# Attention output stage retimed to run two chunks behind, with normalisation split into a factor step and a gating step

A Trainium2 kernel in raw Bass, reviewed for correctness before it was run.

## The reference

~~~python
import numpy as np
import jax
import jax.numpy as jnp
def _softmax(x, axis=-1):
    return jax.nn.softmax(x, axis=axis)
def _gelu(x):
    return jax.nn.gelu(x, approximate=True)
def _silu(x):
    return jax.nn.silu(x)
def _sigmoid(x):
    return jax.nn.sigmoid(x)
def _layernorm(x, axis=-1, eps=1e-05):
    m = jnp.mean(x, axis=axis, keepdims=True)
    v = jnp.var(x, axis=axis, keepdims=True)
    return (x - m) / jnp.sqrt(v + eps)
def _scatter_add(tgt, idx, src, axis=0):
    return tgt.at[idx].add(src)
def _segment_sum(src, seg, n):
    return jax.ops.segment_sum(src, seg, n)
kernel_name = 'mk_seq_postln_d1_jaxref_r4_fd8ac3'
def setup_inputs(seed: int=0):
    np.random.seed(seed)
    _w = jnp.asarray
    def _L0_attn_setup():
        import jax, jax.numpy as jnp
        import numpy as np
        B, T, D = (1, 512, 512)
        H, DK, DV, M = (16, 64, 128, 64)
        KEY_DIM, VALUE_DIM = (H * DK, H * DV)
        EPS = 1e-05
        CLAMP_MIN, CLAMP_MAX = (-32.0, 32.0)
        XAVIER_GAIN = 2.0 ** (-2.5)
        def _chunk_abc(q, k, v, s):
            scale = q.shape[-1] ** (-0.5)
            z = jax.lax.cumlogsumexp(s, axis=2)
            g = jnp.exp(jnp.concatenate([z[:, :, :1], z[:, :, :-1]], axis=2) - z)
            p = jnp.exp(s - z)
            tfirst = lambda x: jnp.moveaxis(x, 2, 0)
            qT, kT, vT, pT, gT = map(tfirst, (q * scale, k, v, p, g))
            b, h = (q.shape[0], q.shape[1])
            hk0 = jnp.zeros((b, h, q.shape[-1], s.shape[-1]), q.dtype)
            def step_k(hk, x):
                q_t, k_t, p_t, g_t = x
                hk = hk * g_t[:, :, None, :] + k_t[..., None] * p_t[:, :, None, :]
                return (hk, jnp.einsum('bhk,bhkm->bhm', q_t, hk))
            _, okT = jax.lax.scan(step_k, hk0, (qT, kT, pT, gT))
            pvT = jax.nn.softmax(okT, axis=-1)
            hv0 = jnp.zeros((b, h, s.shape[-1], v.shape[-1]), q.dtype)
            def step_v(hv, x):
                pv_t, v_t, p_t, g_t = x
                hv = hv * g_t[..., None] + p_t[..., None] * v_t[:, :, None, :]
                return (hv, jnp.einsum('bhm,bhmv->bhv', pv_t, hv))
            _, ovT = jax.lax.scan(step_v, hv0, (pvT, vT, pT, gT))
            return jnp.moveaxis(ovT, 0, 2)
        key = jax.random.key(seed)
        ks = jax.random.split(key, 8)
        def w(k, fan_in, fan_out):
            std = XAVIER_GAIN * np.sqrt(2.0 / (fan_in + fan_out))
            return jax.random.normal(k, (fan_in, fan_out), jnp.float32) * std
        return {'hidden_states': jax.random.normal(ks[0], (B, T, D), jnp.float32), 'Wq': w(ks[1], D, KEY_DIM), 'Wk': w(ks[2], D, KEY_DIM), 'Wv': w(ks[3], D, VALUE_DIM), 'Wg': w(ks[4], D, VALUE_DIM), 'Ws': w(ks[5], D, H * M), 'Wo': w(ks[6], VALUE_DIM, D), 'g_norm_weight': jnp.ones((DV,), jnp.float32)}
    _L0_attn_in = _L0_attn_setup()
    def _L0_ffn_setup():
        import jax, jax.numpy as jnp
        import numpy as np
        B, S, D, H = (4, 512, 512, 2048)
        def fwht(x):
            orig_shape = x.shape
            n = orig_shape[-1]
            x = x.reshape(-1, n)
            h = 1
            while h < n:
                xb = x.reshape(-1, n // (2 * h), 2, h)
                a = xb[:, :, 0, :]
                b = xb[:, :, 1, :]
                x = jnp.stack([a + b, a - b], axis=2).reshape(-1, n)
                h *= 2
            scale = jnp.asarray(1.0 / np.sqrt(n), dtype=x.dtype)
            return (x * scale).reshape(orig_shape)
        key = jax.random.key(seed)
        kx, k1, k2, k3 = jax.random.split(key, 4)
        x = jax.random.normal(kx, (B, S, D), dtype=jnp.float32)
        W1 = jax.random.normal(k1, (H, D), dtype=jnp.float32) * (1.0 / np.sqrt(D))
        W2 = jax.random.normal(k2, (D, H), dtype=jnp.float32) * (1.0 / np.sqrt(H))
        W3 = jax.random.normal(k3, (H, D), dtype=jnp.float32) * (1.0 / np.sqrt(D))
        return {'x': x, 'W1': W1, 'W2': W2, 'W3': W3}
    _L0_ffn_in = _L0_ffn_setup()
    _d = {'L0_attn_hidden_states': _L0_attn_in['hidden_states'], 'L0_attn_Wq': _L0_attn_in['Wq'], 'L0_attn_Wk': _L0_attn_in['Wk'], 'L0_attn_Wv': _L0_attn_in['Wv'], 'L0_attn_Wg': _L0_attn_in['Wg'], 'L0_attn_Ws': _L0_attn_in['Ws'], 'L0_attn_Wo': _L0_attn_in['Wo'], 'L0_attn_g_norm_weight': _L0_attn_in['g_norm_weight'], 'L0_ffn_W1': _L0_ffn_in['W1'], 'L0_ffn_W2': _L0_ffn_in['W2'], 'L0_ffn_W3': _L0_ffn_in['W3']}
    _x0 = _d['L0_attn_hidden_states']
    _d['L0_attn_hidden_states'] = jax.random.normal(jax.random.fold_in(jax.random.key(seed), 1), (2, 2048, 512), dtype=_x0.dtype)
    del _x0
    return _d
def reference(L0_attn_hidden_states, L0_attn_Wq, L0_attn_Wk, L0_attn_Wv, L0_attn_Wg, L0_attn_Ws, L0_attn_Wo, L0_attn_g_norm_weight, L0_ffn_W1, L0_ffn_W2, L0_ffn_W3):
    def _L0_attn_ref(hidden_states, Wq, Wk, Wv, Wg, Ws, Wo, g_norm_weight):
        import jax, jax.numpy as jnp
        import numpy as np
        B, T, D = (1, 512, 512)
        H, DK, DV, M = (16, 64, 128, 64)
        KEY_DIM, VALUE_DIM = (H * DK, H * DV)
        EPS = 1e-05
        CLAMP_MIN, CLAMP_MAX = (-32.0, 32.0)
        XAVIER_GAIN = 2.0 ** (-2.5)
        def _chunk_abc(q, k, v, s):
            scale = q.shape[-1] ** (-0.5)
            z = jax.lax.cumlogsumexp(s, axis=2)
            g = jnp.exp(jnp.concatenate([z[:, :, :1], z[:, :, :-1]], axis=2) - z)
            p = jnp.exp(s - z)
            tfirst = lambda x: jnp.moveaxis(x, 2, 0)
            qT, kT, vT, pT, gT = map(tfirst, (q * scale, k, v, p, g))
            b, h = (q.shape[0], q.shape[1])
            hk0 = jnp.zeros((b, h, q.shape[-1], s.shape[-1]), q.dtype)
            def step_k(hk, x):
                q_t, k_t, p_t, g_t = x
                hk = hk * g_t[:, :, None, :] + k_t[..., None] * p_t[:, :, None, :]
                return (hk, jnp.einsum('bhk,bhkm->bhm', q_t, hk))
            _, okT = jax.lax.scan(step_k, hk0, (qT, kT, pT, gT))
            pvT = jax.nn.softmax(okT, axis=-1)
            hv0 = jnp.zeros((b, h, s.shape[-1], v.shape[-1]), q.dtype)
            def step_v(hv, x):
                pv_t, v_t, p_t, g_t = x
                hv = hv * g_t[..., None] + p_t[..., None] * v_t[:, :, None, :]
                return (hv, jnp.einsum('bhm,bhmv->bhv', pv_t, hv))
            _, ovT = jax.lax.scan(step_v, hv0, (pvT, vT, pT, gT))
            return jnp.moveaxis(ovT, 0, 2)
        b, t, _ = hidden_states.shape
        to_heads = lambda x, d: jnp.transpose(x.reshape(b, t, H, d), (0, 2, 1, 3))
        q = to_heads(hidden_states @ Wq, DK)
        k = to_heads(hidden_states @ Wk, DK)
        v = to_heads(hidden_states @ Wv, DV)
        s = jnp.clip(to_heads(hidden_states @ Ws, M), CLAMP_MIN, CLAMP_MAX)
        o = jnp.transpose(_chunk_abc(q, k, v, s), (0, 2, 1, 3))
        g = (hidden_states @ Wg).reshape(b, t, H, DV)
        o = o * jax.lax.rsqrt(jnp.mean(jnp.square(o), axis=-1, keepdims=True) + EPS) * g_norm_weight
        o = o * (g * jax.nn.sigmoid(g))
        return o.reshape(b, t, VALUE_DIM) @ Wo
    def _L0_ffn_ref(x, W1, W2, W3):
        import jax, jax.numpy as jnp
        import numpy as np
        B, S, D, H = (4, 512, 512, 2048)
        def fwht(x):
            orig_shape = x.shape
            n = orig_shape[-1]
            x = x.reshape(-1, n)
            h = 1
            while h < n:
                xb = x.reshape(-1, n // (2 * h), 2, h)
                a = xb[:, :, 0, :]
                b = xb[:, :, 1, :]
                x = jnp.stack([a + b, a - b], axis=2).reshape(-1, n)
                h *= 2
            scale = jnp.asarray(1.0 / np.sqrt(n), dtype=x.dtype)
            return (x * scale).reshape(orig_shape)
        up_gate = jnp.einsum('bsd,hd->bsh', x, W1)
        up_lin = jnp.einsum('bsd,hd->bsh', x, W3)
        hidden = jax.nn.silu(up_gate) * up_lin
        hidden = fwht(hidden)
        out = jnp.einsum('bsh,dh->bsd', hidden, W2)
        return out
    x = L0_attn_hidden_states
    x = _layernorm(x + _L0_attn_ref(x, L0_attn_Wq, L0_attn_Wk, L0_attn_Wv, L0_attn_Wg, L0_attn_Ws, L0_attn_Wo, L0_attn_g_norm_weight), axis=-1)
    x = _layernorm(x + _L0_ffn_ref(x, L0_ffn_W1, L0_ffn_W2, L0_ffn_W3), axis=-1)
    return x
_drawn_inputs = setup_inputs
def setup_inputs(seed=0):
    import zlib
    import numpy as np
    out = dict(_drawn_inputs(seed))
    spreads = {'L0_attn_g_norm_weight': (1.0, 0.6)}
    factors = {'L0_attn_Wq': 8.0,
     'L0_attn_Wk': 8.0,
     'L0_attn_Wv': 5.125,
     'L0_attn_Wg': 5.15,
     'L0_attn_Ws': 8.0,
     'L0_attn_Wo': 5.149}
    for name, (base, spread) in spreads.items():
        noise = np.random.default_rng([zlib.crc32(name.encode()), seed]).standard_normal(out[name].shape)
        drawn = base * np.exp(spread * noise) if base else spread * noise
        out[name] = jnp.asarray(drawn.astype(out[name].dtype))
    for name, factor in factors.items():
        out[name] = (out[name] * factor).astype(out[name].dtype)
    return out
~~~

## The kernel before

This version passed the check below.

Parts that the change does not touch are left out, as marked.

~~~python
from contextlib import ExitStack
import numpy as np
import concourse.bass as bass
from concourse import mybir
ALU = mybir.AluOpType
ACT = mybir.ActivationFunctionType
AX_X = mybir.AxisListType.X
F32 = mybir.dt.float32
F32R = mybir.dt.float32r
P = 128
B, T, D = 2, 2048, 512
H, DK, DV, M = 16, 64, 128, 64
FF = 2048
EPS = 1e-5
CLAMP = 32.0
KT = D // P
HG = 4
NG = H // HG
PAIRS = HG // 2
ST = 2 * P
NB = T // ST
NCH = B * T // P
NST = B * T // ST
QC, KC, SC, VC, GC = 0, HG * DK, 2 * HG * DK, 2 * HG * DK + HG * M, 2 * HG * DK + HG * M + HG * DV
WC = GC + HG * DV
WTILES = KT * WC // 512
OTILES = HG
STAGED = WTILES + OTILES + 2 * NST
HT = 4
NHG = FF // (HT * P)
TT = 4
NFS = B * T // (TT * P)
NTILE = B * T // P
RING = 4
ONE = 1
FSTAGED = 3 * HT + TT
# ... lines 37 to 43 left out
NEWTON = 1 + 3 * 3
# ... lines 45 to 54 left out
def hadamard_of_w2(nc, consts, w2t, w2f):
    A = FF // P
    scale = float(np.float32(1.0 / np.sqrt(FF))) * 0.5
    NS = 4
    STEPS = (1, 2, 4, 8)
    with ExitStack() as ctx:
        sb = lambda n, s, d=F32: ctx.enter_context(nc.sbuf_tensor(n, s, d))
        sem = lambda n: ctx.enter_context(nc.semaphore(n))
# ... lines 63 to 65 left out
        bank = [ctx.enter_context(nc.psum_tensor(f"hbank{j}", [P, 4, P], F32)) for j in range(4)]
# ... lines 67 to 121 left out
def attention(nc, consts, x_tok, xt, wt, wo, gw, yacc):
    with ExitStack() as ctx:
        sb = lambda n, s, d=F32: ctx.enter_context(nc.sbuf_tensor(n, s, d))
        ps = lambda n, s: ctx.enter_context(nc.psum_tensor(n, s, F32))
        sem = lambda n: ctx.enter_context(nc.semaphore(n))
# ... lines 127 to 129 left out
        w_hi, w_lo = sb("w_hi", [P, KT, WC], F32R), sb("w_lo", [P, KT, WC], F32R)
        wo_hi, wo_lo = sb("wo_hi", [P, HG, D], F32R), sb("wo_lo", [P, HG, D], F32R)
        w_hi_flat = w_hi[:, :, :].rearrange("p k c -> p (k c)")
        w_lo_flat = w_lo[:, :, :].rearrange("p k c -> p (k c)")
# ... lines 134 to 142 left out
        k_tok, e_tok = ke[:, 0], ke[:, 1]
        rz = sb("rz", [P, HG, M])
        v_tok = sb("v_tok", [P, HG, DV])
        gate = sb("gate", [P, HG * DV])
        qk = sb("qk", [P, 2, PAIRS, P])
        ep = sb("ep", [P, 2, PAIRS, P])
        sm = sb("sm", [P, HG, M])
        pv = sb("pv", [P, HG, M])
        pvT = sb("pvT", [P, PAIRS, P])
        hk = [sb(f"hk{b}", [P, PAIRS, 2 * M]) for b in range(B)]
        hv = [sb(f"hv{b}", [P, PAIRS, 2 * DV]) for b in range(B)]
        ow = sb("ow", [P, HG, DV])
        oT_hi, oT_lo = sb("oT_hi", [P, HG * P], F32R), sb("oT_lo", [P, HG * P], F32R)
        row_max, row_sum, row_rcp = sb("row_max", [P, HG]), sb("row_sum", [P, HG]), sb("row_rcp", [P, HG])
        ssq, t1, t2, t3, fac = (sb(n, [P, HG]) for n in ("ssq", "t1", "t2", "t3", "fac"))
        bk_v = ps("bk_v", [P, 512])
        bk_g = ps("bk_g", [P, 512])
        bk_ab = [ps(f"bk_ab{e}", [P, 2, PAIRS, P]) for e in range(2)]
        bk_ok = ps("bk_ok", [P, 512])
        bk_ov = ps("bk_ov", [P, HG, DV])
        bk_t = ps("bk_t", [P, 512])
        bk_u = ps("bk_u", [P, 512])
# ... lines 165 to 170 left out
        q_ready, k_ready = sem("q_ready"), sem("k_ready")
        ke_done, ke_ready = sem("ke_done"), sem("ke_ready")
        qk_done, qk_ready = sem("qk_done"), sem("qk_ready")
        rz_done, rz_ready = sem("rz_done"), sem("rz_ready")
        v_done, v_ready = sem("v_done"), sem("v_ready")
        ok_done, okz_ready, max_ready, sub_ready = sem("ok_done"), sem("okz_ready"), sem("max_ready"), sem("sub_ready")
        exp_ready, sum_ready, pv_ready = sem("exp_ready"), sem("sum_ready"), sem("pv_ready")
# ... lines 178 to 183 left out
        t1_ready, t2_ready, t3_ready, fac_ready = sem("t1_ready"), sem("t2_ready"), sem("t3_ready"), sem("fac_ready")
        ow_ready = sem("ow_ready")
        hv_done, hv_ready = sem("hv_done"), sem("hv_ready")
        oT_done, oT_hi_ready, oT_lo_ready = sem("oT_done"), sem("oT_hi_ready"), sem("oT_lo_ready")
        y_done, y_added = sem("y_done"), sem("y_added")
        zeroed, newton = sem("zeroed"), sem("newton")
        def steps(eng, one_step):
            one_step(0)
            with eng.Fori(1, NB - 1) as i:
                one_step(i)
            one_step(NB - 1)
        def chunk(g, i, r):
            return NCH * g + 4 * i + (r + 1)
        def super_(g, i, b):
            return NST * g + 2 * i + (b + 1)
# ... lines 199 to 202 left out
        def _(sp):
            sp.dma_start(cst[:, :, :], consts[:, 0:2 * P].rearrange("p (a c) -> p a c", a=2)).then_inc(cst_in, 16)
            sp.dma_start(gwc[:, :], gw).then_inc(cst_in, 16)
            with sp.Fori(0, NG) as g:
                for w in range(WTILES + OTILES):
                    sp.wait_ge(st_lo, ONE + STAGED * g + max(w - 1, 0))
                    src = wt[g, w] if w < WTILES else wo[g, w - WTILES]
                    sp.dma_start(stage[w % 2][:, :], src).then_inc(staged[w % 2], 16)
                with sp.Fori(0, NB) as i:
                    for b in range(B):
                        for half in range(2):
# ... lines 214 to 216 left out
        def _(pool):
# ... lines 218 to 226 left out
            with pool.Fori(0, NG) as g:
                pool.wait_ge(st_lo, ONE + STAGED * g + (WTILES + OTILES))
                x_low(g, 0, 0)
                def one_step(i):
                    x_low(g, i, 1)
                    if not (isinstance(i, int) and i == NB - 1):
                        x_low(g, i + 1, 0)
                steps(pool, one_step)
        @block.scalar
        def _(act):
# ... lines 237 to 253 left out
            def square_o(g, i, r):
                act.wait_ge(ov_done, chunk(g, i, r))
                act.activation(ow[:, :, :], bk_ov[:, :, :], ACT.Square).then_inc(sq_ready, 1)
            def o_high(g, i, r):
                act.wait_ge(oT_done, chunk(g, i, r))
                act.activation(oT_hi[:, :], bk_t[:, :], ACT.Copy).then_inc(oT_hi_ready, 1)
            with act.Fori(0, NG) as g:
                for w in range(WTILES + OTILES):
                    act.wait_ge(staged[w % 2], (STAGED // 2 * g + (w // 2 + 1)) * 16)
                    if w == 0:
                        act.wait_ge(g_done, ONE + NCH * g)
                    if w < WTILES:
                        act.activation(w_hi_flat[:, 512 * w:512 * w + 512], stage[w % 2][:, :], ACT.Copy)\
                            .then_inc(st_hi, 1)
                    else:
                        if w == WTILES:
                            act.wait_ge(y_done, ONE + NCH * g)
                        act.activation(wo_hi[:, w - WTILES, :], stage[w % 2][:, :], ACT.Copy,
                                       scale=gwc[:, 0:1]).then_inc(st_hi, 1)
                x_high(g, 0, 0)
                exp_s(g, 0, 0)
                q_copy(g, 0, 0)
                k_copy(g, 0, 0)
                def one_step(i):
                    start = isinstance(i, int) and i == 0
                    end = isinstance(i, int) and i == NB - 1
                    for r in range(4):
                        b = r // 2
                        n = chunk(g, i, r)
                        nxt = (i, 1) if r < 2 else (i + 1, 0)
                        if not (start and r == 0):
                            square_o(g, i, r - 1)
                        if r % 2 == 0 and not (end and r == 2):
                            act.wait_ge(g_done, ONE + n - 1)
                            x_high(g, *nxt)
                        act.wait_ge(ke_done, n)
                        act.activation(ke[:, :, :, :], bk_t[:, :].rearrange("p (a c t) -> p a c t", a=2, c=2),
                                       ACT.Copy).then_inc(ke_ready, 1)
                        act.wait_ge(rz_done, n)
                        act.activation(rz[:, :, :], bk_u[:, 0:HG * M].rearrange("p (h m) -> p h m", h=HG),
                                       ACT.Copy).then_inc(rz_ready, 1)
                        act.wait_ge(v_done, n)
                        act.activation(v_tok[:, :, :], bk_v[:, :].rearrange("p (h v) -> p h v", h=HG),
                                       ACT.Copy).then_inc(v_ready, 1)
                        act.wait_ge(sub_ready, n)
                        act.activation(sm[:, :, :], sm[:, :, :], ACT.Exp, scale=DK ** -0.5).then_inc(exp_ready, 1)
                        if not (start and r == 0):
                            o_high(g, i, r - 1)
                        act.wait_ge(g_done, ONE + n)
                        act.activation(gate[:, :], bk_g[:, :], ACT.Tanh, scale=0.5).then_inc(tanh_ready, 1)
                        act.wait_ge(pvT_done, n)
                        act.activation(pvT[:, :, :], bk_ok[:, 256:512].rearrange("p (a t) -> p a t", a=PAIRS),
                                       ACT.Copy).then_inc(pvT_ready, 1)
                        if not (end and r >= 2):
                            if r % 2 == 0:
                                exp_s(g, *nxt)
                            else:
                                q_copy(g, *nxt)
                                k_copy(g, *nxt)
                steps(act, one_step)
                square_o(g, NB - 1, 3)
                o_high(g, NB - 1, 3)
        @block.vector
        def _(dve):
            dve.wait_ge(cst_in, 32)
            dve.wait_ge(x_in, 64)
            def clip_s(g, i, b):
                dve.wait_ge(s_done, super_(g, i, b))
                dve.tensor_scalar(eT[b][:, :, :], bk_g[:, :].rearrange("p (a t) -> p a t", a=PAIRS),
                                  CLAMP, -CLAMP, ALU.min, ALU.max).then_inc(clipped, 1)
            def scan_e(g, i, b):
                dve.wait_ge(e_ready, super_(g, i, b))
                for a in range(PAIRS):
                    dve.tensor_tensor_scan(zT[b][:, a, :], eT[b][:, a, :], eT[b][:, a, :], carry[b][:, a:a + 1],
                                           ALU.add, ALU.max).then_inc(scanned, 1)
# ... lines 329 to 333 left out
            def update_hv(g, i, r):
                b = r % 4 // 2
                dve.wait_ge(hv_done, chunk(g, i, r))
                upd = bk_u[:, :].rearrange("p (a c) -> p a c", a=PAIRS)
                for e in range(2):
                    rows, cols = slice(64 * e, 64 * e + 64), slice(DV * e, DV * e + DV)
                    dve.tensor_tensor(hv[b][rows, :, cols], hv[b][rows, :, cols], upd[rows, :, cols], ALU.add)\
                        .then_inc(hv_ready, 1)
            def update_hk(g, i, r):
                b = r // 2
                dve.wait_ge(hk_done, chunk(g, i, r))
                upd = bk_u[:, 256:512].rearrange("p (a c) -> p a c", a=PAIRS)
                for e in range(2):
                    rows, cols = slice(64 * e, 64 * e + 64), slice(M * e, M * e + M)
                    dve.tensor_tensor(hk[b][rows, :, cols], hk[b][rows, :, cols], upd[rows, :, cols], ALU.add)\
                        .then_inc(hk_ready, 1)
            def norm_o(g, i, r):
                n = chunk(g, i, r)
                dve.wait_ge(sq_ready, n)
                dve.tensor_reduce(ssq[:, :], ow[:, :, :], AX_X, ALU.add).then_inc(ssq_ready, 1)
                dve.wait_ge(ssq_ready, n)
                dve.wait_ge(rcp_ready, n)
                dve.tensor_tensor(t1[:, :], ssq[:, :], row_rcp[:, :], ALU.mult).then_inc(t1_ready, 1)
                dve.wait_ge(t1_ready, n)
                dve.tensor_tensor(t2[:, :], t1[:, :], row_rcp[:, :], ALU.mult).then_inc(t2_ready, 1)
                dve.wait_ge(t2_ready, n)
                dve.tensor_scalar(t1[:, :], t2[:, :], 1.0, DV * EPS, ALU.mult, ALU.add).then_inc(t3_ready, 1)
                dve.wait_ge(t3_ready, n)
                rsqrt(dve, t1[:, :], t3[:, :], t2[:, :], newton, NEWTON * (n - 1))
                dve.wait_ge(newton, NEWTON * n)
                dve.scalar_tensor_tensor(out=fac[:, :], in0=t3[:, :], scalar=0.5 * DV ** 0.5, in1=row_rcp[:, :],
                                         op0=ALU.mult, op1=ALU.mult).then_inc(fac_ready, 1)
                dve.wait_ge(fac_ready, n)
                dve.wait_ge(gate_ready, ONE + n)
                for h in range(HG):
                    dve.scalar_tensor_tensor(out=ow[:, h, :], in0=bk_ov[:, h, :], scalar=fac[:, h:h + 1],
                                             in1=gate[:, h * DV:(h + 1) * DV], op0=ALU.mult, op1=ALU.mult)\
                        .then_inc(ow_ready, 1)
            def o_low(g, i, r):
                dve.wait_ge(oT_hi_ready, chunk(g, i, r))
                dve.tensor_tensor(oT_lo[:, :], bk_t[:, :], oT_hi[:, :], ALU.subtract).then_inc(oT_lo_ready, 1)
            def add_y(g, i, r):
                at = T // P * (r % 4 // 2) + 2 * i + (r % 2) if r >= 0 else T // P + 2 * i - 1
                dve.wait_ge(y_done, ONE + chunk(g, i, r))
                dve.tensor_tensor(yacc[:, at, :], yacc[:, at, :], bk_v[:, :], ALU.add).then_inc(y_added, 1)
            with dve.Fori(0, NG) as g:
                for w in range(WTILES + OTILES):
                    dve.wait_ge(st_hi, STAGED * g + w + 1)
                    if w < WTILES:
                        part = slice(512 * w, 512 * w + 512)
                        dve.tensor_tensor(w_lo_flat[:, part], stage[w % 2][:, :], w_hi_flat[:, part],
                                          ALU.subtract).then_inc(st_lo, 1)
                    else:
                        dve.scalar_tensor_tensor(out=wo_lo[:, w - WTILES, :], in0=stage[w % 2][:, :],
                                                 scalar=gwc[:, 0:1], in1=wo_hi[:, w - WTILES, :],
                                                 op0=ALU.mult, op1=ALU.subtract).then_inc(st_lo, 1)
                for b in range(B):
                    for t in (hk[b], hv[b]):
                        dve.memset(t[:, :, :], 0.0).then_inc(zeroed, 1)
                    dve.memset(carry[b][:, :], 0.0).then_inc(zeroed, 1)
                dve.wait_ge(zeroed, 6 * g + 6)
                clip_s(g, 0, 0)
                scan_e(g, 0, 0)
                invert_z(g, 0, 0)
                def one_step(i):
                    start = isinstance(i, int) and i == 0
                    end = isinstance(i, int) and i == NB - 1
                    for r in range(4):
                        b = r // 2
                        n = chunk(g, i, r)
                        nxt = (i, 1) if r < 2 else (i + 1, 0)
                        first = start and r == 0
                        more = not (end and r >= 2)
                        if not first:
                            update_hv(g, i, r - 1)
                            norm_o(g, i, r - 1)
                        dve.wait_ge(qk_done, n)
                        mask = causal.unsqueeze(1).broadcast_to([P, PAIRS, P])
                        for e in range(2):
                            dve.tensor_tensor(qk[:, e], bk_ab[e][:, 0], mask, ALU.mult).then_inc(qk_ready, 1)
                        if r % 2 == 1 and more:
                            scan_e(g, *nxt)
                        dve.wait_ge(ok_done, n)
                        dve.wait_ge(rz_ready, n)
                        dve.tensor_tensor(sm[:, :, :], bk_ok[:, 0:HG * M].rearrange("p (h m) -> p h m", h=HG),
                                          rz[:, :, :], ALU.mult).then_inc(okz_ready, 1)
                        dve.wait_ge(okz_ready, n)
                        dve.tensor_reduce(row_max[:, :], sm[:, :, :], AX_X, ALU.max).then_inc(max_ready, 1)
                        dve.wait_ge(max_ready, n)
                        dve.tensor_tensor(sm[:, :, :], sm[:, :, :], row_max[:, :].unsqueeze(2).broadcast_to([P, HG, M]),
                                          ALU.subtract).then_inc(sub_ready, 1)
                        update_hk(g, i, r)
                        if not first:
                            o_low(g, i, r - 1)
                        dve.wait_ge(exp_ready, n)
                        dve.tensor_tensor(pv[:, :, :], sm[:, :, :], rz[:, :, :], ALU.mult).then_inc(pv_ready, 1)
                        dve.tensor_reduce(row_sum[:, :], sm[:, :, :], AX_X, ALU.add).then_inc(sum_ready, 1)
                        dve.wait_ge(sum_ready, n)
                        dve.reciprocal(row_rcp[:, :], row_sum[:, :]).then_inc(rcp_ready, 1)
                        dve.wait_ge(tanh_ready, n)
                        dve.scalar_tensor_tensor(out=gate[:, :], in0=gate[:, :], scalar=1.0, in1=bk_g[:, :],
                                                 op0=ALU.add, op1=ALU.mult).then_inc(gate_ready, 1)
                        if not first:
                            add_y(g, i, r - 1)
                        if r % 2 == 1 and more:
                            invert_z(g, *nxt)
                        dve.wait_ge(ep_done, n)
                        for e in range(2):
                            dve.tensor_tensor(ep[:, e], bk_ab[e][:, 1], mask, ALU.mult).then_inc(ep_ready, 1)
                        if r % 2 == 0 and more:
                            clip_s(g, *nxt)
                steps(dve, one_step)
                update_hv(g, NB - 1, 3)
                norm_o(g, NB - 1, 3)
                o_low(g, NB - 1, 3)
                add_y(g, NB - 1, 3)
        @block.tensor
        def _(pe):
            for started in (st_lo, g_done, y_done, gate_ready, y_added, oT_lo_ready, ep_ready, hv_ready, hk_ready,
                            pvT_ready, ow_ready):
                pe.sem_inc(started, ONE)
            pe.wait_ge(cst_in, 32)
            def transposed(out, b, col, a):
                c = slice(col + a * P, col + a * P + P)
                return split_product(pe, out[:, a * ST:(a + 1) * ST],
                                     [((w_hi[:, k, c], w_lo[:, k, c]), (x_hi[b][:, k, :], x_lo[b][:, k, :]))
                                      for k in range(KT)])
            def by_token(out, b, half, col):
# ... lines 462 to 466 left out
            def values(g, i, r):
                b = r % 4 // 2
                n = chunk(g, i, r)
                pe.wait_ge(ep_ready, ONE + 2 * n)
                pe.wait_ge(hv_ready, ONE + 2 * n - 2)
                pe.wait_ge(ow_ready, ONE + 4 * n - 4)
                pe.wait_ge(v_ready, n)
                for a in range(PAIRS):
                    pe.matmul(bk_ov[:, 2 * a:2 * a + 2, :], pvT[:, a, :], hv[b][:, a, :].rearrange("p (e v) -> p e v", e=2),
# ... lines 476 to 484 left out
                mm.then_inc(hv_done, 1)
            def turn_o(g, i, r):
                n = chunk(g, i, r)
                pe.wait_ge(ow_ready, ONE + 4 * n)
                for h in range(HG):
                    mm = pe.transpose(bk_t[:, P * h:P * h + P], ow[:, h, :], ident)
                mm.then_inc(oT_done, 1)
            def project_y(g, i, r):
                pe.wait_ge(oT_lo_ready, ONE + chunk(g, i, r))
                split_product(pe, bk_v[:, :], [((oT_hi[:, P * h:P * h + P], oT_lo[:, P * h:P * h + P]),
                                                (wo_hi[:, h, :], wo_lo[:, h, :])) for h in range(HG)])\
                    .then_inc(y_done, 1)
            with pe.Fori(0, NG) as g:
                pe.wait_ge(zeroed, 6 * g + 6)
                pe.wait_ge(st_lo, ONE + tile_x(g, 0, 0, 1))
                pe.wait_ge(gate_ready, ONE + NCH * g)
                for a in range(PAIRS):
                    mm = transposed(bk_g, 0, SC, a)
                mm.then_inc(s_done, 1)
                pe.wait_ge(y_added, ONE + NCH * g)
                for a in range(PAIRS):
                    mm = transposed(bk_v, 0, KC, a)
# ... lines 507 to 509 left out
                    mm = transposed(bk_g, 0, QC, a)
                mm.then_inc(q_done, 1)
                def one_step(i):
                    start = isinstance(i, int) and i == 0
                    end = isinstance(i, int) and i == NB - 1
                    for r in range(4):
                        b, half = r // 2, r % 2
                        n = chunk(g, i, r)
                        nxt = (i, 1) if r < 2 else (i + 1, 0)
                        nb = 1 - b
                        m = super_(g, *nxt)
                        first = start and r == 0
                        more = not (end and r >= 2)
                        t = slice(half * P, half * P + P)
                        if not first:
                            values(g, i, r - 1)
                        if half == 0:
                            pe.wait_ge(k_ready, super_(g, i, b))
                            pe.wait_ge(e_ready, super_(g, i, b))
                            pe.wait_ge(q_ready, super_(g, i, b))
                            pe.wait_ge(z_ready, super_(g, i, b))
                        pe.wait_ge(oT_lo_ready, ONE + (n - 2 if not first else NCH * g))
                        for a in range(PAIRS):
                            pe.transpose(bk_t[:, P * a:P * a + P], kT[b][:, a, t], ident)
                        for a in range(PAIRS):
                            mm = pe.transpose(bk_t[:, 256 + P * a:256 + P * a + P], eT[b][:, a, t], ident)
                        mm.then_inc(ke_done, 1)
                        pe.wait_ge(ep_ready, ONE + 2 * n - 2)
                        for a in range(PAIRS):
                            for e in range(2):
                                rows = slice(64 * e, 64 * e + 64)
                                mm = pe.matmul(bk_ab[e][:, 0, a, :], kT[b][rows, a, t], qT[b][rows, a, t],
                                               start=True, stop=True)
                        mm.then_inc(qk_done, 1)
                        pe.wait_ge(hv_ready, ONE + 2 * n - 2)
                        for a in range(PAIRS):
                            mm = pe.transpose(bk_u[:, P * a:P * a + P], zT[b][:, a, t], ident)
                        mm.then_inc(rz_done, 1)
                        if half == 0:
                            pe.wait_ge(k_ready, super_(g, i, b))
                        elif start and r == 1:
                            pe.wait_ge(v_ready, n - 1)
                        else:
                            pe.wait_ge(y_added, ONE + n - 2)
                        if not first and half == 0 and end and r == 2:
                            pe.wait_ge(y_added, ONE + n - 2)
                        if end and r == 3:
                            pe.wait_ge(y_added, ONE + n - 2)
                        by_token(bk_v, b, half, VC).then_inc(v_done, 1)
                        pe.wait_ge(qk_ready, 2 * n)
                        pe.wait_ge(ke_ready, n)
                        pe.wait_ge(hk_ready, ONE + 2 * n - 2)
                        pe.wait_ge(pvT_ready, ONE + n - 1)
                        for a in range(PAIRS):
                            pe.matmul(bk_ok[:, P * a:P * a + P], qT[b][:, a, t], hk[b][:, a, :], start=True, stop=False)
                            for e in range(2):
                                o = P * a + M * e
                                mm = pe.matmul(bk_ok[:, o:o + M], qk[:, e, a, :], e_tok[:, a, M * e:M * e + M],
                                               start=False, stop=(e == 1))
                        mm.then_inc(ok_done, 1)
                        pe.wait_ge(rz_ready, n)
                        for a in range(PAIRS):
                            mm = pe.matmul(bk_u[:, 256 + P * a:256 + P * a + P], k_tok[:, a, :], e_tok[:, a, :],
                                           start=True, stop=True)
                        mm.then_inc(hk_done, 1)
                        if not first:
                            turn_o(g, i, r - 1)
                        if half == 0:
                            pe.wait_ge(q_ready, super_(g, i, b))
                        elif more:
                            pe.wait_ge(clipped, m)
                        else:
                            pe.wait_ge(gate_ready, ONE + n - 1)
                        by_token(bk_g, b, half, GC).then_inc(g_done, 1)
                        if not first:
                            pe.wait_ge(v_ready, n)
                            project_y(g, i, r - 1)
                        pe.wait_ge(pv_ready, n)
                        for a in range(PAIRS):
                            mm = pe.transpose(bk_ok[:, 256 + P * a:256 + P * a + P],
                                              pv[:, 2 * a:2 * a + 2, :].rearrange("p h m -> p (h m)"), ident)
                        mm.then_inc(pvT_done, 1)
                        if more:
                            pe.wait_ge(gate_ready, ONE + n)
                            if half == 0:
                                pe.wait_ge(st_lo, ONE + tile_x(g, *nxt, 1))
                            transposed(bk_g, nb, SC if half == 0 else QC, 0)
                        pe.wait_ge(pvT_ready, ONE + n)
                        pe.wait_ge(qk_ready, 2 * n)
                        for a in range(PAIRS):
                            for e in range(2):
                                rows = slice(64 * e, 64 * e + 64)
                                mm = pe.matmul(bk_ab[e][:, 1, a, :], eT[b][rows, a, t], pvT[rows, a, :],
                                               start=True, stop=True)
                        mm.then_inc(ep_done, 1)
                        if more:
                            mm = transposed(bk_g, nb, SC if half == 0 else QC, 1)
                            mm.then_inc(s_done if half == 0 else q_done, 1)
                            if half == 1:
                                pe.wait_ge(y_added, ONE + n - 1)
                                for a in range(PAIRS):
                                    mm = transposed(bk_v, nb, KC, a)
                                mm.then_inc(k_done, 1)
                steps(pe, one_step)
                values(g, NB - 1, 3)
                turn_o(g, NB - 1, 3)
                pe.wait_ge(y_added, ONE + chunk(g, NB - 1, 2))
                project_y(g, NB - 1, 3)
def layernorm(dve, yacc, stats, mv, rstd, spare, stat_ready, mv_ready, step, normed):
    with dve.Fori(0, NTILE) as n:
        dve.bn_stats(stats[:, n, :], yacc[:, n, :]).then_inc(stat_ready, 1)
    dve.wait_ge(stat_ready, NTILE)
    for n in range(NTILE):
        dve.bn_aggr(mv[:, n, :], stats[:, n, :]).then_inc(mv_ready, 1)
    dve.wait_ge(mv_ready, NTILE)
    dve.tensor_scalar(spare[:, 0, :], mv[:, :, 1], 1.0, EPS, ALU.mult, ALU.add).then_inc(step, 1)
    dve.wait_ge(step, 1)
    rsqrt(dve, spare[:, 0, :], rstd[:, :], spare[:, 1, :], step, 1)
    dve.wait_ge(step, 1 + NEWTON)
    for n in range(NTILE):
        dve.tensor_scalar(yacc[:, n, :], yacc[:, n, :], mv[:, n, 0:1], rstd[:, n:n + 1], ALU.subtract, ALU.mult)\
            .then_inc(normed, 1)
def norm_and_turn(nc, consts, yacc, x1t):
    with ExitStack() as ctx:
        sb = lambda n, s, d=F32: ctx.enter_context(nc.sbuf_tensor(n, s, d))
        sem = lambda n: ctx.enter_context(nc.semaphore(n))
# ... lines 636 to 639 left out
        bank = [ctx.enter_context(nc.psum_tensor(f"tbank{j}", [P, KT, P], F32)) for j in range(4)]
# ... lines 641 to 645 left out
        block = ctx.enter_context(nc.Block())
        assert TT == 4 and NFS % 2 == 0
        @block.sync
        def _(sp):
# ... lines 650 to 691 left out
def feed_forward(nc, x1t, w13, w2f, yacc):
    with ExitStack() as ctx:
        sb = lambda n, s, d=F32: ctx.enter_context(nc.sbuf_tensor(n, s, d))
        ps = lambda n, s: ctx.enter_context(nc.psum_tensor(n, s, F32))
        sem = lambda n: ctx.enter_context(nc.semaphore(n))
        NW = 3 * HT
# ... lines 698 to 710 left out
        h_hi_ready, h_lo_ready = sem("h_hi_ready"), sem("h_lo_ready")
        y_done, y_added = sem("fy_done"), sem("fy_added")
        per = NW + KT * NFS
        assert NW % RING == 0 and KT == RING and HT == 4 and TT == 4
        block = ctx.enter_context(nc.Block())
        def hidden(g, s, h):
            return HT * NFS * g + HT * s + (h + 1)
        @block.sync
        def _(sp):
            with sp.Fori(0, NHG) as g:
                for w in range(NW):
                    sp.wait_ge(st_lo, ONE + per * g + max(w - RING + 1, 0))
                    src = w13[g, w] if w < 2 * KT else w2f[HT * g + (w - 2 * KT)]
                    sp.dma_start(stage[w % RING][:, :], src).then_inc(staged[w % RING], 16)
                with sp.Fori(0, NFS) as s:
# ... lines 726 to 729 left out
        def _(act):
# ... lines 731 to 734 left out
            with act.Fori(0, NHG) as g:
# ... lines 736 to 741 left out
                def one_step(s):
                    for h in range(HT):
# ... lines 744 to 748 left out
                        act.activation(h_hi[:, h, :], hid[h % 2][:, :], ACT.Copy).then_inc(h_hi_ready, 1)
                    if not isinstance(s, int):
                        x_high(g, s + 1)
                with act.Fori(0, NFS - 1) as s:
# ... lines 753 to 755 left out
        def _(pool):
# ... lines 757 to 760 left out
            with pool.Fori(0, NHG) as g:
                pool.wait_ge(st_lo, ONE + per * g + NW)
                x_low(g, 0)
                def one_step(s):
                    for h in range(HT):
                        n = hidden(g, s, h)
                        pool.wait_ge(h_hi_ready, n)
                        pool.tensor_tensor(h_lo[:, h, :], hid[h % 2][:, :], h_hi[:, h, :], ALU.subtract)\
                            .then_inc(h_lo_ready, 1)
                    if not isinstance(s, int):
                        x_low(g, s + 1)
                with pool.Fori(0, NFS - 1) as s:
# ... lines 773 to 775 left out
        def _(dve):
            with dve.Fori(0, NHG) as g:
# ... lines 778 to 781 left out
                with dve.Fori(0, NFS) as s:
                    for h in range(HT):
# ... lines 784 to 790 left out
                        if h >= 2:
                            dve.wait_ge(h_lo_ready, ONE + n - 2)
                        else:
                            dve.wait_ge(h_lo_ready, ONE + HT * NFS * g + HT * s)
                        dve.tensor_tensor(hid[h % 2][:, :], th[h % 2][:, :], bk_up[h % 2][:, :], ALU.mult)\
                            .then_inc(hid_ready, 1)
                    for t in range(TT):
                        dve.wait_ge(y_done, ONE + TT * NFS * g + TT * s + (t + 1))
                        dve.tensor_tensor(yacc[:, TT * s + t, :], yacc[:, TT * s + t, :], bk_y[t][:, :], ALU.add)\
                            .then_inc(y_added, 1)
        @block.tensor
        def _(pe):
            for started in (st_lo, y_done, h_lo_ready, hid_ready, y_added):
                pe.sem_inc(started, ONE)
            with pe.Fori(0, NHG) as g:
                with pe.Fori(0, NFS) as s:
                    pe.wait_ge(st_lo, ONE + per * g + KT * s + (NW + KT))
                    for h in range(HT):
                        n = hidden(g, s, h)
                        c = slice(h * P, h * P + P)
                        if h >= 2:
                            pe.wait_ge(hid_ready, ONE + n - 2)
                        else:
                            pe.wait_ge(hid_ready, ONE + HT * NFS * g + HT * s)
                        for bank, w0, done in ((bk_gate, 0, gate_done), (bk_up, KT, up_done)):
                            split_product(pe, bank[h % 2][:, :],
                                          [((w_hi[:, w0 + k, c], w_lo[:, w0 + k, c]), (x_hi[:, k, :], x_lo[:, k, :]))
                                           for k in range(KT)]).then_inc(done, 1)
                    pe.wait_ge(y_added, ONE + TT * NFS * g + TT * s)
                    for h in range(HT):
                        pe.wait_ge(h_lo_ready, ONE + hidden(g, s, h))
# ... lines 822 to 829 left out
def norm_and_store(nc, yacc, out):
    with ExitStack() as ctx:
        sb = lambda n, s, d=F32: ctx.enter_context(nc.sbuf_tensor(n, s, d))
        sem = lambda n: ctx.enter_context(nc.semaphore(n))
# ... lines 834 to 847 left out
def program(nc, consts, x_tok, xt, wt, wo, gw, w13, w2t, w2f, x1t, out):
    with ExitStack() as ctx:
        yacc = ctx.enter_context(nc.sbuf_tensor("yacc", [P, NTILE, D], F32))
# ... lines 851 to 856 left out
def kernel(**inputs):
# ... lines 858 to 863 left out
    def tiles(w, n):
        return np.ascontiguousarray(w.reshape(KT, P, n, 512).transpose(0, 2, 1, 3))
    xt = np.ascontiguousarray(x.reshape(B, NB, ST, 2, 2, P).transpose(0, 1, 3, 5, 4, 2)).reshape(B, NB, 2, P, 512)
    groups = []
    for g in range(NG):
        side = np.concatenate([wq[:, g * HG * DK:(g + 1) * HG * DK], wk[:, g * HG * DK:(g + 1) * HG * DK],
                               ws[:, g * HG * M:(g + 1) * HG * M], wv[:, g * HG * DV:(g + 1) * HG * DV],
                               wg[:, g * HG * DV:(g + 1) * HG * DV]], axis=1)
        flat = side.reshape(KT, P, WC).transpose(1, 0, 2).reshape(P, WTILES, 512)
        groups.append(flat.transpose(1, 0, 2))
    wt = np.ascontiguousarray(np.stack(groups))
    wo = np.ascontiguousarray(np.asarray(inputs["L0_attn_Wo"]).reshape(NG, HG, P, D))
    gw = np.ascontiguousarray(np.asarray(inputs["L0_attn_g_norm_weight"]).reshape(P, 1))
    w13 = np.ascontiguousarray(np.stack([w.T.reshape(KT, P, NHG, 512).transpose(2, 0, 1, 3) for w in (w1, w3)],
# ... lines 878 to 886 left out
    aps = [nc.dram_tensor(n, a.shape, mybir.dt.from_np(a.dtype), kind="ExternalInput").ap() for n, a in arrays.items()]
    w2f = nc.dram_tensor("w2f", (FF // P, P, D), F32, kind="Internal").ap()
    x1t = nc.dram_tensor("x1t", (NFS, KT, P, TT * P), F32, kind="Internal").ap()
    out = nc.dram_tensor("out", (B, T, D), F32, kind="ExternalOutput").ap()
# ... lines 891 to 894 left out
~~~

## The change

The attention loop is software-pipelined so that PE, ACT and DVE wait on each other less. The transpose of the gated output, its high/low split, the output projection and the add into `yacc` now run two chunks behind the current chunk instead of one. `norm_o` becomes `factor_o`, which follows the causal masking of `qk`, and `gate_o`, which follows the softmax subtraction. An extra wait on ACT, new waits on PE and an epilogue for the last two chunks keep the shared banks and tiles in order.

~~~diff
--- before.py
+++ after.py
@@ -280,8 +280,10 @@
                     for r in range(4):
                         b = r // 2
                         n = chunk(g, i, r)
                         nxt = (i, 1) if r < 2 else (i + 1, 0)
+                        if not (start and r < 2):
+                            o_high(g, i, r - 2)
                         if not (start and r == 0):
                             square_o(g, i, r - 1)
                         if r % 2 == 0 and not (end and r == 2):
                             act.wait_ge(g_done, ONE + n - 1)
@@ -296,11 +298,10 @@
                         act.activation(v_tok[:, :, :], bk_v[:, :].rearrange("p (h v) -> p h v", h=HG),
                                        ACT.Copy).then_inc(v_ready, 1)
                         act.wait_ge(sub_ready, n)
                         act.activation(sm[:, :, :], sm[:, :, :], ACT.Exp, scale=DK ** -0.5).then_inc(exp_ready, 1)
-                        if not (start and r == 0):
-                            o_high(g, i, r - 1)
                         act.wait_ge(g_done, ONE + n)
+                        act.wait_ge(ow_ready, ONE + HG * (n - 1))
                         act.activation(gate[:, :], bk_g[:, :], ACT.Tanh, scale=0.5).then_inc(tanh_ready, 1)
                         act.wait_ge(pvT_done, n)
                         act.activation(pvT[:, :, :], bk_ok[:, 256:512].rearrange("p (a t) -> p a t", a=PAIRS),
                                        ACT.Copy).then_inc(pvT_ready, 1)
@@ -310,8 +311,9 @@
                             else:
                                 q_copy(g, *nxt)
                                 k_copy(g, *nxt)
                 steps(act, one_step)
+                o_high(g, NB - 1, 2)
                 square_o(g, NB - 1, 3)
                 o_high(g, NB - 1, 3)
         @block.vector
         def _(dve):
@@ -346,9 +348,9 @@
                 for e in range(2):
                     rows, cols = slice(64 * e, 64 * e + 64), slice(M * e, M * e + M)
                     dve.tensor_tensor(hk[b][rows, :, cols], hk[b][rows, :, cols], upd[rows, :, cols], ALU.add)\
                         .then_inc(hk_ready, 1)
-            def norm_o(g, i, r):
+            def factor_o(g, i, r):
                 n = chunk(g, i, r)
                 dve.wait_ge(sq_ready, n)
                 dve.tensor_reduce(ssq[:, :], ow[:, :, :], AX_X, ALU.add).then_inc(ssq_ready, 1)
                 dve.wait_ge(ssq_ready, n)
@@ -362,8 +364,10 @@
                 rsqrt(dve, t1[:, :], t3[:, :], t2[:, :], newton, NEWTON * (n - 1))
                 dve.wait_ge(newton, NEWTON * n)
                 dve.scalar_tensor_tensor(out=fac[:, :], in0=t3[:, :], scalar=0.5 * DV ** 0.5, in1=row_rcp[:, :],
                                          op0=ALU.mult, op1=ALU.mult).then_inc(fac_ready, 1)
+            def gate_o(g, i, r):
+                n = chunk(g, i, r)
                 dve.wait_ge(fac_ready, n)
                 dve.wait_ge(gate_ready, ONE + n)
                 for h in range(HG):
                     dve.scalar_tensor_tensor(out=ow[:, h, :], in0=bk_ov[:, h, :], scalar=fac[:, h:h + 1],
@@ -372,9 +376,9 @@
             def o_low(g, i, r):
                 dve.wait_ge(oT_hi_ready, chunk(g, i, r))
                 dve.tensor_tensor(oT_lo[:, :], bk_t[:, :], oT_hi[:, :], ALU.subtract).then_inc(oT_lo_ready, 1)
             def add_y(g, i, r):
-                at = T // P * (r % 4 // 2) + 2 * i + (r % 2) if r >= 0 else T // P + 2 * i - 1
+                at = T // P * (r % 4 // 2) + 2 * i + r % 2 - 2 * (r < 0)
                 dve.wait_ge(y_done, ONE + chunk(g, i, r))
                 dve.tensor_tensor(yacc[:, at, :], yacc[:, at, :], bk_v[:, :], ALU.add).then_inc(y_added, 1)
             with dve.Fori(0, NG) as g:
                 for w in range(WTILES + OTILES):
@@ -403,15 +407,19 @@
                         n = chunk(g, i, r)
                         nxt = (i, 1) if r < 2 else (i + 1, 0)
                         first = start and r == 0
                         more = not (end and r >= 2)
+                        behind = start and r < 2
+                        if not behind:
+                            o_low(g, i, r - 2)
                         if not first:
                             update_hv(g, i, r - 1)
-                            norm_o(g, i, r - 1)
                         dve.wait_ge(qk_done, n)
                         mask = causal.unsqueeze(1).broadcast_to([P, PAIRS, P])
                         for e in range(2):
                             dve.tensor_tensor(qk[:, e], bk_ab[e][:, 0], mask, ALU.mult).then_inc(qk_ready, 1)
+                        if not first:
+                            factor_o(g, i, r - 1)
                         if r % 2 == 1 and more:
                             scan_e(g, *nxt)
                         dve.wait_ge(ok_done, n)
                         dve.wait_ge(rz_ready, n)
@@ -421,31 +429,34 @@
                         dve.tensor_reduce(row_max[:, :], sm[:, :, :], AX_X, ALU.max).then_inc(max_ready, 1)
                         dve.wait_ge(max_ready, n)
                         dve.tensor_tensor(sm[:, :, :], sm[:, :, :], row_max[:, :].unsqueeze(2).broadcast_to([P, HG, M]),
                                           ALU.subtract).then_inc(sub_ready, 1)
+                        if not first:
+                            gate_o(g, i, r - 1)
                         update_hk(g, i, r)
-                        if not first:
-                            o_low(g, i, r - 1)
                         dve.wait_ge(exp_ready, n)
                         dve.tensor_tensor(pv[:, :, :], sm[:, :, :], rz[:, :, :], ALU.mult).then_inc(pv_ready, 1)
                         dve.tensor_reduce(row_sum[:, :], sm[:, :, :], AX_X, ALU.add).then_inc(sum_ready, 1)
                         dve.wait_ge(sum_ready, n)
                         dve.reciprocal(row_rcp[:, :], row_sum[:, :]).then_inc(rcp_ready, 1)
                         dve.wait_ge(tanh_ready, n)
                         dve.scalar_tensor_tensor(out=gate[:, :], in0=gate[:, :], scalar=1.0, in1=bk_g[:, :],
                                                  op0=ALU.add, op1=ALU.mult).then_inc(gate_ready, 1)
-                        if not first:
-                            add_y(g, i, r - 1)
+                        if not behind:
+                            add_y(g, i, r - 2)
                         if r % 2 == 1 and more:
                             invert_z(g, *nxt)
                         dve.wait_ge(ep_done, n)
                         for e in range(2):
                             dve.tensor_tensor(ep[:, e], bk_ab[e][:, 1], mask, ALU.mult).then_inc(ep_ready, 1)
                         if r % 2 == 0 and more:
                             clip_s(g, *nxt)
                 steps(dve, one_step)
+                o_low(g, NB - 1, 2)
                 update_hv(g, NB - 1, 3)
-                norm_o(g, NB - 1, 3)
+                factor_o(g, NB - 1, 3)
+                gate_o(g, NB - 1, 3)
+                add_y(g, NB - 1, 2)
                 o_low(g, NB - 1, 3)
                 add_y(g, NB - 1, 3)
         @block.tensor
         def _(pe):
@@ -520,16 +531,25 @@
                         m = super_(g, *nxt)
                         first = start and r == 0
                         more = not (end and r >= 2)
                         t = slice(half * P, half * P + P)
+                        behind = start and r < 2
+                        if not behind:
+                            pe.wait_ge(ke_ready, n - 1)
+                            turn_o(g, i, r - 2)
                         if not first:
                             values(g, i, r - 1)
                         if half == 0:
                             pe.wait_ge(k_ready, super_(g, i, b))
                             pe.wait_ge(e_ready, super_(g, i, b))
                             pe.wait_ge(q_ready, super_(g, i, b))
                             pe.wait_ge(z_ready, super_(g, i, b))
-                        pe.wait_ge(oT_lo_ready, ONE + (n - 2 if not first else NCH * g))
+                        if behind:
+                            pe.wait_ge(oT_lo_ready, ONE + NCH * g)
+                            if r == 1:
+                                pe.wait_ge(ke_ready, n - 1)
+                        else:
+                            pe.wait_ge(oT_lo_ready, ONE + n - 2)
                         for a in range(PAIRS):
                             pe.transpose(bk_t[:, P * a:P * a + P], kT[b][:, a, t], ident)
                         for a in range(PAIRS):
                             mm = pe.transpose(bk_t[:, 256 + P * a:256 + P * a + P], eT[b][:, a, t], ident)
@@ -546,16 +566,12 @@
                             mm = pe.transpose(bk_u[:, P * a:P * a + P], zT[b][:, a, t], ident)
                         mm.then_inc(rz_done, 1)
                         if half == 0:
                             pe.wait_ge(k_ready, super_(g, i, b))
-                        elif start and r == 1:
+                        elif behind:
                             pe.wait_ge(v_ready, n - 1)
                         else:
-                            pe.wait_ge(y_added, ONE + n - 2)
-                        if not first and half == 0 and end and r == 2:
-                            pe.wait_ge(y_added, ONE + n - 2)
-                        if end and r == 3:
-                            pe.wait_ge(y_added, ONE + n - 2)
+                            pe.wait_ge(y_added, ONE + n - 3)
                         by_token(bk_v, b, half, VC).then_inc(v_done, 1)
                         pe.wait_ge(qk_ready, 2 * n)
                         pe.wait_ge(ke_ready, n)
                         pe.wait_ge(hk_ready, ONE + 2 * n - 2)
@@ -571,20 +587,18 @@
                         for a in range(PAIRS):
                             mm = pe.matmul(bk_u[:, 256 + P * a:256 + P * a + P], k_tok[:, a, :], e_tok[:, a, :],
                                            start=True, stop=True)
                         mm.then_inc(hk_done, 1)
-                        if not first:
-                            turn_o(g, i, r - 1)
                         if half == 0:
                             pe.wait_ge(q_ready, super_(g, i, b))
                         elif more:
                             pe.wait_ge(clipped, m)
                         else:
                             pe.wait_ge(gate_ready, ONE + n - 1)
                         by_token(bk_g, b, half, GC).then_inc(g_done, 1)
-                        if not first:
-                            pe.wait_ge(v_ready, n)
-                            project_y(g, i, r - 1)
+                        pe.wait_ge(v_ready, n)
+                        if not behind:
+                            project_y(g, i, r - 2)
                         pe.wait_ge(pv_ready, n)
                         for a in range(PAIRS):
                             mm = pe.transpose(bk_ok[:, 256 + P * a:256 + P * a + P],
                                               pv[:, 2 * a:2 * a + 2, :].rearrange("p h m -> p (h m)"), ident)
@@ -605,14 +619,20 @@
                         if more:
                             mm = transposed(bk_g, nb, SC if half == 0 else QC, 1)
                             mm.then_inc(s_done if half == 0 else q_done, 1)
                             if half == 1:
-                                pe.wait_ge(y_added, ONE + n - 1)
+                                if not behind:
+                                    pe.wait_ge(y_added, ONE + n - 2)
                                 for a in range(PAIRS):
                                     mm = transposed(bk_v, nb, KC, a)
                                 mm.then_inc(k_done, 1)
                 steps(pe, one_step)
+                pe.wait_ge(ke_ready, chunk(g, NB - 1, 3))
+                turn_o(g, NB - 1, 2)
                 values(g, NB - 1, 3)
+                pe.wait_ge(y_added, ONE + chunk(g, NB - 1, 1))
+                project_y(g, NB - 1, 2)
+                pe.wait_ge(oT_lo_ready, ONE + chunk(g, NB - 1, 2))
                 turn_o(g, NB - 1, 3)
                 pe.wait_ge(y_added, ONE + chunk(g, NB - 1, 2))
                 project_y(g, NB - 1, 3)
 def layernorm(dve, yacc, stats, mv, rstd, spare, stat_ready, mv_ready, step, normed):
~~~

## The check

The check is the build for the chip, then a run in the instruction-level simulator with its race detector on. The run must end, and the outputs must be finite and agree with the reference within bounds. The ways it can end:

A. it passes
B. a data race: two accesses to the same memory (SBUF, PSUM or DRAM) that nothing orders, a PSUM bank conflict among them
C. a semaphore race: a wait that different increments can meet, or an increment or clear that is not ordered with a wait and can change what the wait sees
D. deadlock or hang: instructions wait on each other for ever, whether the build finds the cycle, the simulator stops, or the run times out
E. NaN or inf turns up in an output or on the way
F. wrong values: finite, but they differ from the reference by more than the check allows
G. a read of memory that was never written or still holds another tile's data, or an access out of bounds
H. the build refuses the kernel: no space, an operand or instruction that the hardware rules do not allow, or a check of the builder such as low-precision accumulation
I. the chip stops the program with an error

## The review, before the run

Let n be the global chunk number. At chunk n the code runs `turn_o`, `o_high`, `o_low`, `project_y` and `add_y` for n-2. It runs `values`, `square_o`, `factor_o` and `gate_o` for n-1.

**Counts.** Each group has 32 chunks. The n-2 stages skip two chunks and have two epilogue calls, 30+2. The n-1 stages are 31+1. Thresholds such as `ONE + NCH * g` stay exact.

**bk_v**, the least trusted place, carries v(n), then y(n-2), then k on odd halves.
- v(n) on an even half waits for `k_ready`. On an odd half it follows y(n-3) and waits `y_added, ONE + n - 3`.
- At start r=1 no y has been written, so `v_ready, n - 1` is the right wait.
- y(n-2) follows the unconditional `pe.wait_ge(v_ready, n)`.
- k follows `y_added, ONE + n - 2`. At start r=1 the `v_ready` wait alone suffices.
- End r=2 writes y(r=0), and end r=3 waits for exactly that. The epilogue waits for chunk 1, then chunk 2.

**bk_t.** `turn_o(n-2)` overwrites the k/e transposes of n-1 after `ke_ready, n - 1`. The k/e transposes of n follow `oT_lo_ready, ONE + n - 2`. Start r=1 has its own `ke_ready` wait. In the epilogue, the second `turn_o` waits for the low half of chunk 2.

**ow.** `square_o(n-1)` overwrites what `turn_o(n-2)` reads. ACT has already waited for `oT_done` in `o_high(n-2)`, and PE issues `turn_o` before `values`. `gate_o` writes after `fac_ready`, which follows the reduction over the squares.

**bk_ov.** `values(n-1)` waits for `ow_ready` at 1+4(n-2), so `gate_o(n-2)` has finished reading. `square_o` and `gate_o` are separated by `sq_ready`.

**gate.** `gate_o(n-1)` now comes after `sub_ready(n)`, so the old ordering against tanh(n) is gone. The new `ow_ready, ONE + HG * (n - 1)` restores it and covers all four heads. At n=1 it needs 1, which PE's initial `sem_inc` supplies. PE and DVE are the only incrementers, and DVE's increments depend on PE having started, so the wait is unambiguous.

**oT_hi, oT_lo.** `o_high(n-2)` follows `turn_o(n-2)`, which PE issues after `project_y(n-3)`. The Trainium skill's TensorE page says matmuls complete in program order, so `oT_done` covers those reads.

**fac, row_rcp.** `factor_o(n-1)` reads `row_rcp` before chunk n rewrites it, with the `fac_ready` wait between. `fac` is rewritten only after `sq_ready`, which depends through `values` on the previous `ow_ready`.

**bk_u, bk_ab, bk_ok, bk_g.** Their waits are unchanged. `update_hk` moves behind `gate_o` but stays ahead of `ep`, so the later PE overwrite is still ordered.

**Deadlock.**
- PE's opening wait needs `gate_o(n-2)`, which is in DVE chunk n-1.
- `o_low(n-2)` needs ACT's `o_high`, the first operation of ACT chunk n.
- tanh(n) needs `gate_o(n-1)`, which DVE reaches before its `tanh_ready` wait.
- `add_y(n-2)` needs `project_y(n-2)`, which precedes PE's `pv_ready` wait and the odd-half `y_added` wait.
- The DVE epilogue puts `add_y(2)` before `o_low(3)`. PE puts `project_y(2)` before `turn_o(3)`. The two agree.
- At a group boundary, `g_done` and `y_done` still protect the weights.

**Indices.** `at` for r=-2 is 16+2i-2, and for r=-1 it is 16+2i-1. Both name batch 1 of step i-1. The two behind chunks make no call, so i=0 never yields a negative step.

**Numerics, build.** The arithmetic is unchanged, and no buffer, bank or semaphore is added.

Each suspicion above is closed by a quoted wait or by program order. What remains is the omitted lines, chiefly the tail of `values`, which the change does not touch.

Chances: A 89%, B 4%, C 1%, D 3%, E 0.5%, F 1.5%, G 0.5%, H 0.4%, I 0.1%.

Forecast: A

## The result

The version passed the check.

## Which parts matter

Each of these was run through the same check:

- the change without its part at lines 284 to 314 (from `if not (start and r == 0):`) of the kernel before: deadlocked ("DeadlockException: Deadlock detected! / simulate(): machine quiescent with 38 timeline(s) still parked — deadlock: /   core 0 I-1243: parked on SemWait { wait: SyncWait { sync_type: semaphore, id: 143, ant_name: Some("tanh_ready"), wait_mode: sem_ge_reg, wait_value: None, wait_reg: Some("DVE_tmp_1156") }, receive_overhead_ns: 7 }")
- the change without its part at lines 531 to 576 (from `pe.wait_ge(oT_lo_ready, ONE + (n - 2 if not first else NCH * g))`) of the kernel before: failed with a data race ("PsumBankConflict: PSUM bank conflict (core 0): Activation READ(bk_t) and the earlier PE WRITE(bk_t) both use PSUM bank 6, partitions 0-31, and nothing orders them: the earlier instruction is PE instruction #272 and engine Activation is only synchronized with PE instructions through #268. Two engines may not access one 2048-byte PSUM bank within the same 32-partition quadrant at the same time, reads included and whether or not their bytes overlap (here partitions 0-127 on PE and 0-127 on Activation): the bank is one single-ported RAM per partition and the")
- the change without its part at lines 584 to 615 (from `if not first:`) of the kernel before: deadlocked ("DeadlockException: Deadlock detected! / simulate(): machine quiescent with 44 timeline(s) still parked — deadlock: /   core 0 I-1311: parked on SemWait { wait: SyncWait { sync_type: semaphore, id: 147, ant_name: Some("ep_done"), wait_mode: sem_ge_reg, wait_value: None, wait_reg: Some("DVE_tmp_1220") }, receive_overhead_ns: 7 }")

## Why

The change moves one chain a chunk later on three engines: `turn_o` on PE, `o_high` on ACT, `o_low` on DVE, `project_y` on PE, `add_y` on DVE. It holds because all links moved together and because orderings lost on the way were replaced. Below, n is the global chunk number.

**ACT must lag as PE does.** In one run ACT kept the old order, with `o_high(g, i, r - 1)` before the tanh. In code order, ACT at chunk n then waits for `turn_o(n-1)`, which PE issues at the top of chunk n+1. While `more` holds, PE first stops in chunk n at `pe.wait_ge(gate_ready, ONE + n)`. DVE raises that only after `tanh_ready`, and ACT's tanh comes after its `o_high`. The run deadlocked with a wait on `tanh_ready` parked, which fits. By the code the first such place is start, r=1.

**The projection must lag as the transpose does.** In another run `project_y(g, i, r - 1)` stayed. It waits in PE chunk n for `oT_lo_ready` of n-1. That needs `turn_o(n-1)`, which stands later on PE, in chunk n+1. PE therefore waits on its own later work through ACT and DVE. DVE gets past its gate and stops at `dve.wait_ge(ep_done, n)`, the wait printed.

**`turn_o` must run once per chunk.** The third run kept the new early `turn_o(g, i, r - 2)` and also the old `turn_o(g, i, r - 1)`. Each chunk but the last of a group is then transposed twice. The first copy's `oT_done` already releases `o_high`, so its read is not ordered against the second copy's writes. The tool reported ACT's `READ(bk_t)` against PE's `WRITE(bk_t)`. ACT was synchronised through PE #268 and the write was #272; the gap of four agrees with the four transposes of one `turn_o`. In the passing code each chunk has one `turn_o`, so the count that `o_high` waits for is raised by the transposes it reads, and the k/e transposes follow `oT_lo_ready, ONE + n - 2`.

The new `ke_ready, n - 1` waits do not carry this bank. PE already passed `pe.wait_ge(ke_ready, n)` before the `bk_ok` products of the previous chunk.

**gate.** Formerly PE's `turn_o(n-1)`, which waits for `ow_ready`, stood before the `bk_g` product that releases tanh(n). That cover is gone. `act.wait_ge(ow_ready, ONE + HG * (n - 1))` replaces it: four increments a chunk plus PE's initial one. Without `ONE`, the last head's read would be uncovered. With n in place of n-1, it would wait for `gate_o(n)`, which needs this very tanh. Not run.

**bk_v.** After the first two chunks of a group, a chunk with `half == 1` writes v(n) over y(n-3) after `y_added, ONE + n - 3`. The old n-2 would ask for a projection that PE issues later in the same chunk, a deadlock. The k product waits for `ONE + n - 2`; at start, r=1, `v_ready, n` is enough because no y was written. Not run alone: the race run also restored the old v(n) waits, but it stopped on `bk_t`.

**Row index.** With r=-2 the new `at` gives 16+2i-2, and with r=-1 it gives 16+2i-1. The old expression would have sent both to 16+2i-1 and given wrong sums. Not run.

The three runs do not isolate the DVE reordering, the epilogues or the `ow_ready` wait. Those rest on the full pass and on reading. The runs also do not show whether the retiming saves time.

## On a chip

The pass shows that the simulator found no unordered access, yet several reuses (such as `oT_hi` after `project_y`) rest on matmuls completing in program order, which the Trainium skill's TensorE page ("TensorE: Matmul & The Clock Gate") states. The arithmetic is unchanged by the diff, but the accuracy of Exp and Tanh on silicon and any gain in time are not shown by anything here.

## The review in hindsight

The forecast of A was right. The step that decided it was following each link of the chain to chunk n-2 on all engines and noticing that "the old ordering against tanh(n) is gone", then counting `ONE + HG * (n - 1)`. The deadlock list also named the two calls that two of the runs put back: `o_high`, as the first operation of ACT chunk n, and `project_y`, before PE's `pv_ready` wait.

One thing it did not note. For `bk_t` the review credits "after `ke_ready, n - 1`" and says start r=1 "has its own `ke_ready` wait". Those waits add nothing, because the unchanged `pe.wait_ge(ke_ready, n)` before the `bk_ok` products already ran in the previous chunk. What the review says of that bank is true; the order it names was already there.

It ranked `bk_v` as least trusted. The runs did not test `bk_v` alone; the one race they showed was on `bk_t`.

## What to carry to other kernels

When a stage is moved to run one trip later, check that every engine's link in that chain moved by the same amount: leaving ACT or the projection one trip early deadlocked, and leaving the old transpose beside the new one raced on its PSUM bank. For each moved call, ask which wait stood inside it and what else that wait protected in its old place. Check that the count which releases a read is raised by the write that the read is meant to see, and that no second write of the same data raises the same semaphore.
